# A change to a kernel

A Trainium2 kernel in Tile for eight cores. Each change is traced through the code before it is run; then its result is given, and at the end why.

## The inputs

From the reference program:

~~~python
kernel_name = 'mk_xattn_seq_d1_seqx_r4_c0a098'
~~~

The reference program's inputs, by name, type and shape, before any split over the cores:

~~~text
x: bfloat16 [2, 1024, 256]
ctx_768: bfloat16 [2, 154, 192]
L0_xattn_ln1_g: bfloat16 [256]
L0_xattn_ln1_b: bfloat16 [256]
L0_xattn_ln2_g: bfloat16 [256]
L0_xattn_ln2_b: bfloat16 [256]
L0_xattn_ln3_g: bfloat16 [256]
L0_xattn_ln3_b: bfloat16 [256]
L0_xattn_sa_wq: bfloat16 [256, 1024]
L0_xattn_sa_wk: bfloat16 [256, 1024]
L0_xattn_sa_wv: bfloat16 [256, 1024]
L0_xattn_sa_wo: bfloat16 [1024, 256]
L0_xattn_sa_bo: bfloat16 [256]
L0_xattn_ca_wq: bfloat16 [256, 1024]
L0_xattn_ca_wk: bfloat16 [192, 1024]
L0_xattn_ca_wv: bfloat16 [192, 1024]
L0_xattn_ca_wo: bfloat16 [1024, 256]
L0_xattn_ca_bo: bfloat16 [256]
L0_xattn_ff_w1: bfloat16 [256, 2048]
L0_xattn_ff_b1: bfloat16 [2048]
L0_xattn_ff_w2: bfloat16 [1024, 256]
L0_xattn_ff_b2: bfloat16 [256]
~~~

## The kernel

This version passes the check below. Lines that stand in the diff are not repeated here, as marked.

~~~python
import contextlib
import functools
import concourse.bass as bass
from concourse import masks, mybir
from concourse.kernels.custom_comms.operand import DstId, remote_transfer
from concourse.libnrt import (
    TRN2_NUM_CORES_PER_NODE,
    PhysicalAddress,
    get_dma_mask_from_physical,
    logical_to_physical_core_id,
)
BF = mybir.dt.bfloat16
F32 = mybir.dt.float32
ACT = mybir.ActivationFunctionType
ALU = mybir.AluOpType
NODE = TRN2_NUM_CORES_PER_NODE
CHIP = [list(range(8))]
EPS = 1e-5
NH = 16
VW = 65
KW = 512
CW = KW + 2 * 4 * VW
def input_shard_spec():
    return {
        "x": ("core_a", ("core_b", "hbm"), None),
        "ctx_768": ("core_a", None, None),
    }
@functools.cache
def phys_table(node):
    return tuple(logical_to_physical_core_id(lg, node, trn_type="TRN2") for lg in range(NODE))
@functools.cache
def routes(node, lg, targets):
    ps = phys_table(node)
    per = min(16, min(bin(get_dma_mask_from_physical(ps[lg], ps[t])).count("1") for t in targets)) // len(targets)
    taken, out = 0, []
    for t in targets:
        free = get_dma_mask_from_physical(ps[lg], ps[t]) & ~taken
        mine = [e for e in range(16) if free >> e & 1][:per]
        assert len(mine) == per
        m = sum(1 << e for e in mine)
        taken |= m
        out.append((t, m))
    return tuple(out)
def arms_n():
    return NODE if phys_table(0) == phys_table(1) else 4 * NODE
def send_to(node, lg, targets, sem, src, dst_of):
    ps = phys_table(node)
    res = []
    for t, m in routes(node, lg, targets):
        pa = PhysicalAddress.from_phys(ps[t])
        res.append(
            remote_transfer(
                dst_ids=[DstId(rid=pa.rid, pnc=pa.pnc)],
                dma_engine_mask=m,
                remote_sem=sem,
                src=src,
                dst=dst_of(t),
            )
        )
    return res
def kernel(tc, ins, outs):
# ... lines 62 to 106 stand in the diff
        nc.gpsimd.memset(neghalf[:], -0.5)
# ... lines 108 to 118 stand in the diff
            nc.vector.bn_aggr(out=mv[:], in_=st[:])
            ve = wp.tile([128, 1], F32, tag="ve", name="ve")
            nc.vector.tensor_scalar(out=ve[:], in0=mv[:, 1:2], scalar1=EPS, scalar2=None, op0=ALU.add)
            rs = wp.tile([128, 1], F32, tag="rs", name="rs")
            nc.gpsimd.tensor_tensor(out=rs[:], in0=ve[:], in1=neghalf[:], op=ALU.pow)
            xh = wp.tile([128, 256], BF, tag="xh", name="xh")
# ... lines 125 to 357 stand in the diff
~~~

## The check

Each version is built for the chip and then run in the instruction-level simulator with its race detector on. The run must end, and the outputs must be finite and agree with the reference within bounds. A version can fail by a data race, a semaphore race, a deadlock, NaN or inf, wrong values, a read of memory that it has not written, or a refusal by the build. The simulator fills memory that was never written with NaN and refuses most reads of bytes that still belong to an earlier tile. Tile gives a tile its slot at its first write; tiles of one tag take their slots in the order in which the code first writes them, while other ready work may be reordered; a deadlock over slots is found when the kernel is built. The race detector takes semaphore waits and drains, with what follows from them, as order. Queue order serves between TensorE's matmuls and transposes, except in the row-tile case below; on another engine it does not order a compute instruction's write after an earlier compute instruction's read, whatever the distance. It also counts as data races, when nothing orders them, two engines on one PSUM bank and 32-partition quadrant, reads included; two matmuls from different row tiles of one tiling mode into one bank and quadrant; and two Pool instructions in which different Q7 cores both read or both write the same 16 partitions, the cores being counted from each operand's start partition. A wait on an engine's compute instruction covers its earlier compute instructions. Most reads of SBUF or PSUM bytes last written under another tensor's name are refused, padding included.

## Change 1, to the kernel above

~~~diff
--- before.py
+++ after.py
@@ -62,45 +62,59 @@
     nc = tc.nc
     I = {k.replace("L0_xattn_", ""): v for k, v in ins.items()}
     out = outs[0]
+    SYNC = mybir.DependencyInfo(mybir.DependencyClass.Sync, mybir.DependencyReason.DATA)
+    ENG = mybir.EngineType
     with (
         tc.sbuf_pool(name="const", bufs=1) as cp,
         tc.sbuf_pool(name="work", bufs=3) as wp,
         tc.psum_pool(name="psc", bufs=2) as pss,
-        tc.psum_pool(name="psm", bufs=4) as psm,
+        tc.psum_pool(name="psa", bufs=2) as psa,
+        tc.psum_pool(name="psm", bufs=2) as psm,
         contextlib.ExitStack() as stack,
     ):
         x_sb = cp.tile([128, 2, 256], BF, name="x_sb")
         nc.sync.dma_start(out=x_sb[:], in_=I["x"].rearrange("o (t p) d -> p (o t) d", p=128))
-        vec = cp.tile([28, 128], BF, name="vec")
-        for i, n in enumerate(("ln1_g", "ln1_b", "ln2_g", "ln2_b", "ln3_g", "ln3_b")):
-            nc.scalar.dma_start(out=vec[2 * i : 2 * i + 2, :], in_=I[n].rearrange("(a b) -> a b", b=128))
-        nc.scalar.dma_start(out=vec[12:28, :], in_=I["ff_b1"].rearrange("(a b) -> a b", b=128))
-        wqkv = cp.tile([128, 4, 3, 2, 256], BF, name="wqkv")
-        for c in range(4):
-            for j, n in enumerate(("sa_wq", "sa_wk", "sa_wv")):
-                nc.sync.dma_start(
-                    out=wqkv[:, c, j],
-                    in_=I[n].rearrange("(k p) n -> p k n", p=128)[:, :, c * 256 : c * 256 + 256],
-                )
+        vec1 = cp.tile([4, 128], BF, name="vec1")
+        for i, n in enumerate(("ln1_g", "ln1_b")):
+            nc.scalar.dma_start(out=vec1[2 * i : 2 * i + 2, :], in_=I[n].rearrange("(a b) -> a b", b=128))
+        wqkv = cp.tile([128, 3, 2, 1024], BF, name="wqkv")
+        WQ = ("sa_wk", "sa_wq", "sa_wv")
+        for lo, hi in ((0, 256), (256, 1024)):
+            for j, n in enumerate(WQ):
+                nc.sync.dma_start(out=wqkv[:, j, :, lo:hi], in_=I[n].rearrange("(k p) n -> p k n", p=128)[:, :, lo:hi])
         ctx_sb = cp.tile([77, 2, 192], BF, name="ctx_sb")
-        nc.sync.dma_start(out=ctx_sb[:], in_=I["ctx_768"].rearrange("o (t p) d -> p (o t) d", p=77))
         cwk = cp.tile([96, 2, 1024], BF, name="cwk")
-        nc.sync.dma_start(out=cwk[:], in_=I["ca_wk"].rearrange("(k p) n -> p k n", p=96))
         cwv = cp.tile([96, 2, 1024], BF, name="cwv")
-        nc.sync.dma_start(out=cwv[:], in_=I["ca_wv"].rearrange("(k p) n -> p k n", p=96))
+        vec2 = cp.tile([24, 128], BF, name="vec2")
         bo = cp.tile([128, 3, 256], BF, name="bo")
-        for j, n in enumerate(("sa_bo", "ca_bo", "ff_b2")):
-            nc.sync.dma_start(out=bo[:, j], in_=I[n][:].unsqueeze(0).to_broadcast([128, 256]))
         wo = cp.tile([128, 8, 256], BF, name="wo")
-        nc.sync.dma_start(out=wo[:], in_=I["sa_wo"].rearrange("(k p) n -> p k n", p=128))
         cwq = cp.tile([128, 2, 1024], BF, name="cwq")
-        nc.sync.dma_start(out=cwq[:], in_=I["ca_wq"].rearrange("(k p) n -> p k n", p=128))
         cwo = cp.tile([128, 8, 256], BF, name="cwo")
-        nc.sync.dma_start(out=cwo[:], in_=I["ca_wo"].rearrange("(k p) n -> p k n", p=128))
         w1 = cp.tile([128, 2, 2048], BF, name="w1")
-        nc.sync.dma_start(out=w1[:], in_=I["ff_w1"].rearrange("(k p) n -> p k n", p=128))
         w2 = cp.tile([128, 8, 256], BF, name="w2")
-        nc.sync.dma_start(out=w2[:], in_=I["ff_w2"].rearrange("(k p) n -> p k n", p=128))
+        def late_loads(after):
+            dmas = [
+                (ctx_sb[:], I["ctx_768"].rearrange("o (t p) d -> p (o t) d", p=77)),
+                (cwk[:], I["ca_wk"].rearrange("(k p) n -> p k n", p=96)),
+                (cwv[:], I["ca_wv"].rearrange("(k p) n -> p k n", p=96)),
+            ]
+            for i, n in enumerate(("ln2_g", "ln2_b", "ln3_g", "ln3_b")):
+                dmas.append((vec2[2 * i : 2 * i + 2, :], I[n].rearrange("(a b) -> a b", b=128)))
+            dmas.append((vec2[8:24, :], I["ff_b1"].rearrange("(a b) -> a b", b=128)))
+            for j, n in enumerate(("sa_bo", "ca_bo", "ff_b2")):
+                dmas.append((bo[:, j], I[n][:].unsqueeze(0).to_broadcast([128, 256])))
+            dmas += [
+                (wo[:], I["sa_wo"].rearrange("(k p) n -> p k n", p=128)),
+                (cwq[:], I["ca_wq"].rearrange("(k p) n -> p k n", p=128)),
+                (cwo[:], I["ca_wo"].rearrange("(k p) n -> p k n", p=128)),
+                (w1[:], I["ff_w1"].rearrange("(k p) n -> p k n", p=128)),
+                (w2[:], I["ff_w2"].rearrange("(k p) n -> p k n", p=128)),
+            ]
+            for o, i in dmas:
+                d = nc.sync.dma_start(out=o, in_=i)
+                tc.add_manual_dep(d.ins, after.ins.name, SYNC, reason="after the exchange starts")
+        warm = cp.tile([128, 512], BF, name="warm")
+        nc.vector.memset(warm[:], 0.0)
         ident = cp.tile([128, 128], BF, name="ident")
         masks.make_identity(nc, ident[:])
         neghalf = cp.tile([128, 1], F32, name="neghalf")
@@ -108,11 +122,13 @@
         nc.scalar.preload_act_table(ACT.Exp)
         def ps1(shape, dt=F32):
             return psm.tile(shape, dt, tag="m", name="m")
-        vps = ps1([128, 28], BF)
-        nc.tensor.transpose(vps[:], vec[:], ident[0:28, 0:28])
-        vecT = cp.tile([128, 28], F32, name="vecT")
-        nc.vector.tensor_copy(out=vecT[:], in_=vps[:])
-        def layernorm_T(src, gi, hT, col):
+        def pacc():
+            return psa.tile([128, 512], F32, tag="acc", name="acc")
+        def psc():
+            return pss.tile([128, 2, 512], F32, tag="sc", name="sc")
+        vec1T = cp.tile([128, 4], F32, name="vec1T")
+        vec2T = cp.tile([128, 24], F32, name="vec2T")
+        def ln_stats(src, name):
             st = wp.tile([128, 6], F32, tag="st", name="st")
             nc.vector.bn_stats(out=st[:], in_=src)
             mv = wp.tile([128, 2], F32, tag="mv", name="mv")
@@ -125,233 +141,349 @@
             nc.vector.tensor_scalar(
                 out=xh[:], in0=src, scalar1=mv[:, 0:1], scalar2=rs[:], op0=ALU.subtract, op1=ALU.mult
             )
+            return xh
+        def ln_T(xh, g, b, hT, col, act=False):
             tp = ps1([128, 2, 128], BF)
             for k in range(2):
                 nc.tensor.transpose(tp[:, k], xh[:, k * 128 : k * 128 + 128], ident[:])
             for k in range(2):
-                nc.vector.tensor_scalar(
-                    out=hT[:, k, col : col + 128], in0=tp[:, k],
-                    scalar1=vecT[:, gi + k : gi + k + 1], scalar2=vecT[:, gi + 2 + k : gi + 3 + k],
-                    op0=ALU.mult, op1=ALU.add,
-                )
-        hT = cp.tile([128, 2, 256], BF, name="hT")
-        for t in range(2):
-            layernorm_T(x_sb[:, t], 0, hT, t * 128)
-        xb = cp.tile([128, 2, 256], F32, name="xb")
-        for t in range(2):
-            nc.gpsimd.tensor_tensor(out=xb[:, t], in0=x_sb[:, t], in1=bo[:, 0], op=ALU.add)
+                o = hT[:, k, col : col + 128]
+                if act:
+                    nc.scalar.activation(out=o, in_=tp[:, k], func=ACT.Identity, scale=g[:, k : k + 1], bias=b[:, k : k + 1])
+                else:
+                    nc.vector.tensor_scalar(out=o, in0=tp[:, k], scalar1=g[:, k : k + 1], scalar2=b[:, k : k + 1],
+                                            op0=ALU.mult, op1=ALU.add)
         qT = [cp.tile([128, 2, 256], BF, name=f"qT{c}") for c in range(4)]
         kv = [cp.tile([128, CW], BF, name=f"kv{c}") for c in range(4)]
         kvr = [cp.tile([128, 3, CW], BF, name=f"kvr{c}") for c in range(4)]
         gath = [cp.tile([128, 7, 256], BF, name=f"gath{t}") for t in range(2)]
+        hT = cp.tile([128, 2, 256], BF, name="hT")
         def kv_views(ap):
             kt = ap[:, 0:KW].rearrange("p (r n) -> p r n", r=2)
             va = ap[:, KW:CW].rearrange("p (t h e) -> p t h e", t=2, h=4)
             return kt, va
         for c in range(4):
-            kt, va = kv_views(kv[c])
-            nc.gpsimd.memset(va[:, :, :, 64:65], 1.0)
-        for t in range(2):
-            nc.gpsimd.memset(gath[t][:], 0.0)
-        def project(c):
-            kt, va = kv_views(kv[c])
-            kp = ps1([128, 2, 256])
+            nc.gpsimd.memset(kv_views(kv[c])[1][:, :, :, 64:65], 1.0)
+        v2 = cp.tile([77, 2, NH, VW], BF, name="v2")
+        nc.gpsimd.memset(v2[:, :, :, 64:65], 1.0)
+        def proj_k(c, j=0, dst=None, eng=None):
+            kp = ps1([128, 2, 256]) if j == 0 else pacc()[:].rearrange("p (r n) -> p r n", r=2)
             for r in range(2):
                 for k in range(2):
-                    nc.tensor.matmul(kp[:, r], lhsT=wqkv[:, c, 1, k, r * 128 : r * 128 + 128], rhs=hT[:, k],
+                    lo = c * 256 + r * 128
+                    nc.tensor.matmul(kp[:, r], lhsT=wqkv[:, j, k, lo : lo + 128], rhs=hT[:, k],
                                      start=(k == 0), stop=(k == 1))
-            nc.vector.tensor_copy(out=kt, in_=kp[:])
+            if j == 0:
+                nc.vector.tensor_copy(out=kv_views(kv[c])[0], in_=kp[:])
+            elif c == 0:
+                nc.scalar.copy(out=qT[c][:], in_=kp[:])
+            else:
+                nc.vector.tensor_copy(out=qT[c][:], in_=kp[:])
+        def proj_v(c):
+            va = kv_views(kv[c])[1]
             vp = ps1([128, 2, 256])
             for t in range(2):
                 for k in range(2):
-                    nc.tensor.matmul(vp[:, t], lhsT=hT[:, k, t * 128 : t * 128 + 128], rhs=wqkv[:, c, 2, k],
-                                     start=(k == 0), stop=(k == 1))
-            nc.scalar.copy(out=va[:, :, :, 0:64], in_=vp[:].rearrange("p t (h e) -> p t h e", h=4))
-            qp = ps1([128, 2, 256])
-            for r in range(2):
-                for k in range(2):
-                    nc.tensor.matmul(qp[:, r], lhsT=wqkv[:, c, 0, k, r * 128 : r * 128 + 128], rhs=hT[:, k],
-                                     start=(k == 0), stop=(k == 1))
-            nc.vector.tensor_copy(out=qT[c][:], in_=qp[:])
-        for c in range(4):
-            project(c)
-        cc = stack.enter_context(
-            tc.collective(replica_groups=CHIP, shared_outs=[k[:] for k in kvr + gath], sems=6)
-        )
-        if True:
-            for c in range(4):
-                for arm in tc.SwitchCoreId([mybir.EngineType.Pool], n=arms_n()):
-                    lg, node = arm.logical, arm.node_id_4 & 1
-                    base = lg - lg % 4
-                    targets = tuple(base + (lg + d) % 4 for d in (1, 2, 3))
-                    cc.remote_dma_fused(
-                        send_to(node, lg, targets, cc.sems[c].sem, kv[c][:],
-                                lambda t: kvr[c][:, (lg - t - 1) % 4])
-                    )
-                cc.wait_inc(cc.sems[c], 15, acquire=[kvr[c][:]])
+                    nc.tensor.matmul(vp[:, t], lhsT=hT[:, k, t * 128 : t * 128 + 128],
+                                     rhs=wqkv[:, 2, k, c * 256 : c * 256 + 256], start=(k == 0), stop=(k == 1))
+            src = vp[:].rearrange("p t (h e) -> p t h e", h=4)
+            if c == 0:
+                return nc.vector.tensor_copy(out=va[:, :, :, 0:64], in_=src)
+            return nc.scalar.copy(out=va[:, :, :, 0:64], in_=src)
         ctxT = cp.tile([96, 2, 154], BF, name="ctxT")
-        cps = ps1([96, 2, 2, 78], BF)
-        for k in range(2):
-            for t in range(2):
-                nc.tensor.transpose(cps[:, k, t, 0:77], ctx_sb[:, t, k * 96 : k * 96 + 96], ident[0:77, 0:77])
-        nc.vector.tensor_copy(out=ctxT[:].rearrange("p k (t n) -> p k t n", t=2), in_=cps[:, :, :, 0:77])
         k2T = cp.tile([128, 8, 154], BF, name="k2T")
-        for j0, n in ((0, 3), (3, 3), (6, 2)):
+        def f_vec2():
+            vps = ps1([128, 24], BF)
+            nc.tensor.transpose(vps[:], vec2[:], ident[0:24, 0:24])
+            nc.vector.tensor_copy(out=vec2T[:], in_=vps[:])
+        def f_ctxT():
+            cps = ps1([96, 2, 2, 78], BF)
+            for k in range(2):
+                for t in range(2):
+                    nc.tensor.transpose(cps[:, k, t, 0:77], ctx_sb[:, t, k * 96 : k * 96 + 96], ident[0:77, 0:77])
+            nc.vector.tensor_copy(out=ctxT[:].rearrange("p k (t n) -> p k t n", t=2), in_=cps[:, :, :, 0:77])
+        def f_k2(j0, n):
             kp = ps1([128, 3, 154])
             for j in range(n):
                 for k in range(2):
                     nc.tensor.matmul(kp[:, j], lhsT=cwk[:, k, (j0 + j) * 128 : (j0 + j) * 128 + 128],
                                      rhs=ctxT[:, k], start=(k == 0), stop=(k == 1))
             nc.vector.tensor_copy(out=k2T[:, j0 : j0 + n], in_=kp[:, 0:n])
-        v2 = cp.tile([77, 2, NH, VW], BF, name="v2")
-        nc.gpsimd.memset(v2[:, :, :, 64:65], 1.0)
-        for t in range(2):
-            for h in range(2):
-                vp = ps1([77, 512])
-                for k in range(2):
-                    nc.tensor.matmul(vp[:], lhsT=ctxT[:, k, t * 77 : t * 77 + 77], rhs=cwv[:, k, h * 512 : h * 512 + 512],
-                                     start=(k == 0), stop=(k == 1))
-                nc.vector.tensor_copy(out=v2[:, t, h * 8 : h * 8 + 8, 0:64],
-                                      in_=vp[:].rearrange("p (h e) -> p h e", e=64))
-        def finish_heads(acc, nheads, o_bf, oT, head0):
-            a = acc[:, 0 : nheads * VW].rearrange("p (h e) -> p h e", e=VW)
-            r = wp.tile([128, 4], F32, tag="r", name="r")
-            nc.vector.reciprocal(out=r[:, 0:nheads], in_=a[:, :, 64])
-            nc.vector.tensor_tensor(
-                out=o_bf[:, 0 : nheads * 64].rearrange("p (h e) -> p h e", e=64),
-                in0=a[:, :, 0:64],
-                in1=r[:, 0:nheads].unsqueeze(2).to_broadcast([128, nheads, 64]),
-                op=ALU.mult,
+        def f_v2(t, h):
+            vp = ps1([77, 512])
+            for k in range(2):
+                nc.tensor.matmul(vp[:], lhsT=ctxT[:, k, t * 77 : t * 77 + 77], rhs=cwv[:, k, h * 512 : h * 512 + 512],
+                                 start=(k == 0), stop=(k == 1))
+            nc.vector.tensor_copy(out=v2[:, t, h * 8 : h * 8 + 8, 0:64],
+                                  in_=vp[:].rearrange("p (h e) -> p h e", e=64))
+        class Chunk:
+            def __init__(self, qsel, ksel, vsel, part, oT, c):
+                self.q, self.k, self.v, self.part, self.oT, self.c = qsel, ksel, vsel, part, oT, c
+                self.acc = None
+                self.pts = {}
+            def qk(self, u, items):
+                n = len(items)
+                part = self.part
+                sc = psc()
+                for s, (r, kt) in enumerate(items):
+                    for hh in range(2):
+                        lo = hh * 64
+                        nc.tensor.matmul(sc[0:part, hh, s * 128 : s * 128 + 128],
+                                         lhsT=self.k(r, kt)[lo : lo + 64], rhs=self.q(r)[lo : lo + 64],
+                                         start=True, stop=True)
+                pt = wp.tile([128, 2, 512], BF, tag="pt", name="pt", bufs=12)
+                nc.scalar.activation(out=pt[0:part], in_=sc[0:part], func=ACT.Exp, scale=0.125)
+                self.pts[u] = (pt, items)
+            def pv(self, u, last=False):
+                first = self.acc is None
+                if first:
+                    self.acc = pacc()
+                pt, items = self.pts.pop(u)
+                for s, (r, kt) in enumerate(items):
+                    for hh in range(2):
+                        idx = r * 2 + hh
+                        nc.tensor.matmul(self.acc[:, idx * VW : idx * VW + VW],
+                                         lhsT=pt[0 : self.part, hh, s * 128 : s * 128 + 128], rhs=self.v(r, kt, hh),
+                                         start=first, stop=last and s >= len(items) - 2, skip_group_check=True)
+                        first = False
+            def norm(self):
+                a = self.acc[:, 0 : 4 * VW].rearrange("p (h e) -> p h e", e=VW)
+                rr = wp.tile([128, 4], F32, tag="r", name="r")
+                nc.vector.reciprocal(out=rr[:], in_=a[:, :, 64])
+                self.o = wp.tile([128, 256], BF, tag="o", name="o")
+                nc.vector.tensor_tensor(
+                    out=self.o[:].rearrange("p (h e) -> p h e", e=64), in0=a[:, :, 0:64],
+                    in1=rr[:].unsqueeze(2).to_broadcast([128, 4, 64]), op=ALU.mult,
+                )
+            def trans(self):
+                tp = ps1([128, 2, 128], BF)
+                for j in range(2):
+                    nc.tensor.transpose(tp[:, j], self.o[:, j * 128 : j * 128 + 128], ident[:])
+                nc.vector.tensor_copy(out=self.oT[:, 2 * self.c : 2 * self.c + 2], in_=tp[:])
+        def self_chunk(t, c, oT):
+            def src(kt):
+                return kv_views(kv[c][:] if kt < 2 else kvr[c][:, kt // 2 - 1])
+            return Chunk(
+                lambda r: qT[c][:, r, t * 128 : t * 128 + 128],
+                lambda r, kt: src(kt)[0][:, r, (kt % 2) * 128 : (kt % 2) * 128 + 128],
+                lambda r, kt, hh: src(kt)[1][:, kt % 2, r * 2 + hh],
+                128, oT, c,
             )
-            tp = ps1([128, 2, 128], BF)
-            for j in range(2):
-                nc.tensor.transpose(tp[:, j], o_bf[:, j * 128 : j * 128 + 128], ident[:])
-            nc.vector.tensor_copy(out=oT[:, head0 // 2 : head0 // 2 + 2], in_=tp[:])
-        def attend(items, part, accs, started, qsel, ksel, vsel):
-            n = len(items)
-            sc = pss.tile([128, 2, 512], F32, tag="sc", name="sc")
-            for s, (p, kt) in enumerate(items):
-                for hh in range(2):
-                    lo = hh * 64
-                    nc.tensor.matmul(sc[0:part, hh, s * 128 : s * 128 + 128],
-                                     lhsT=ksel(p, kt)[lo : lo + 64], rhs=qsel(p)[lo : lo + 64],
-                                     start=True, stop=True)
-            pt = wp.tile([128, 2, 512], BF, tag="pt", name="pt", bufs=4)
-            if n == 4:
-                nc.scalar.activation(out=pt[0:part], in_=sc[0:part], func=ACT.Exp, scale=0.125)
-            else:
-                nc.scalar.activation(out=pt[0:part, :, 0 : n * 128], in_=sc[0:part, :, 0 : n * 128], func=ACT.Exp, scale=0.125)
-            for s, (p, kt) in enumerate(items):
-                for hh in range(2):
-                    key, idx, last = accs[p][0], (p % 2) * 2 + hh, kt == accs[p][1]
-                    nc.tensor.matmul(key[:, idx * VW : idx * VW + VW],
-                                     lhsT=pt[0:part, hh, s * 128 : s * 128 + 128], rhs=vsel(p, kt, hh),
-                                     start=(id(key) not in started), stop=last, skip_group_check=True)
-                    started.add(id(key))
-        def self_attention(t, oT):
-            def qsel(p):
-                return qT[p // 2][:, p % 2, t * 128 : t * 128 + 128]
-            def src(p, kt):
-                c = p // 2
-                if kt < 2:
-                    return kv_views(kv[c])
-                return kv_views(kvr[c][:, kt // 2 - 1])
-            def ksel(p, kt):
-                return src(p, kt)[0][:, p % 2, (kt % 2) * 128 : (kt % 2) * 128 + 128]
-            def vsel(p, kt, hh):
-                return src(p, kt)[1][:, kt % 2, (p % 2) * 2 + hh]
-            for c in range(4):
-                acc = ps1([128, 512])
-                accs = {p: (acc, 7) for p in (2 * c, 2 * c + 1)}
-                started = set()
-                items = [(2 * c + r, kt) for kt in range(8) for r in range(2)]
-                for u in range(4):
-                    attend(items[4 * u : 4 * u + 4], 128, accs, started, qsel, ksel, vsel)
-                o_bf = wp.tile([128, 256], BF, tag="o", name="o")
-                finish_heads(acc, 4, o_bf, oT, 4 * c)
-        def cross_attention(t, q2T, oT):
-            def qsel(p):
-                return q2T[:, p]
-            def ksel(p, kt):
-                return k2T[:, p, kt * 77 : kt * 77 + 77]
-            def vsel(p, kt, hh):
-                return v2[:, kt, 2 * p + hh]
-            for c in range(4):
-                acc = ps1([128, 512])
-                accs = {p: (acc, 1) for p in (2 * c, 2 * c + 1)}
-                attend([(2 * c + r, kt) for kt in range(2) for r in range(2)], 77, accs, set(), qsel, ksel, vsel)
-                o_bf = wp.tile([128, 256], BF, tag="o", name="o")
-                finish_heads(acc, 4, o_bf, oT, 4 * c)
+        def cross_chunk(c, q2T, oT):
+            return Chunk(
+                lambda r: q2T[:, 2 * c + r],
+                lambda r, kt: k2T[:, 2 * c + r, kt * 77 : kt * 77 + 77],
+                lambda r, kt, hh: v2[:, kt, 4 * c + 2 * r + hh],
+                77, oT, c,
+            )
         def out_proj(oT, w, res, dst):
             ps = ps1([128, 256])
             for j in range(8):
                 nc.tensor.matmul(ps[:], lhsT=oT[:, j], rhs=w[:, j], start=(j == 0), stop=(j == 7))
             nc.vector.tensor_tensor(out=dst, in0=ps[:], in1=res, op=ALU.add)
-        def middle(t):
-            oT = wp.tile([128, 8, 128], BF, tag="oT", name="oT", bufs=2)
-            self_attention(t, oT)
-            x1 = wp.tile([128, 256], F32, tag="x1", name="x1", bufs=2)
-            out_proj(oT, wo, xb[:, t], x1[:])
-            x1b = wp.tile([128, 256], F32, tag="x1b", name="x1b", bufs=2)
-            nc.gpsimd.tensor_tensor(out=x1b[:], in0=x1[:], in1=bo[:, 1], op=ALU.add)
-            h2T = wp.tile([128, 2, 128], BF, tag="h2T", name="h2T", bufs=2)
-            layernorm_T(x1[:], 4, h2T, 0)
-            q2T = wp.tile([128, 8, 128], BF, tag="q2T", name="q2T", bufs=2)
-            for g in range(2):
-                qp = ps1([128, 4, 128])
+        def T(shape, dt, name):
+            return [cp.tile(shape, dt, name=f"{name}{t}") for t in range(2)]
+        xb, x1, x1b, x2, x2b = (T([128, 256], F32, n) for n in ("xb", "x1", "x1b", "x2", "x2b"))
+        oT, oT2, q2T, fT = (T([128, 8, 128], BF, n) for n in ("oT", "oT2", "q2T", "fT"))
+        h2T, h3T = (T([128, 2, 128], BF, n) for n in ("h2T", "h3T"))
+        y = T([128, 256], BF, "y")
+        ge = [cp.tile([128, 8, 128], F32, name=f"ge{t}") for t in range(2)]
+        def p_out1(t):
+            nc.gpsimd.tensor_tensor(out=xb[t][:], in0=x_sb[:, t], in1=bo[:, 0], op=ALU.add)
+            out_proj(oT[t], wo, xb[t][:], x1[t][:])
+        xh2, xh3 = {}, {}
+        def p_ln2a(t):
+            xh2[t] = ln_stats(x1[t][:], "2")
+            nc.gpsimd.tensor_tensor(out=x1b[t][:], in0=x1[t][:], in1=bo[:, 1], op=ALU.add)
+        def p_ln2b(t):
+            ln_T(xh2[t], vec2T[:, 0:2], vec2T[:, 2:4], h2T[t], 0)
+        def p_q2(t, g):
+            qp = ps1([128, 4, 128])
+            for j in range(4):
+                for k in range(2):
+                    nc.tensor.matmul(qp[:, j], lhsT=cwq[:, k, (4 * g + j) * 128 : (4 * g + j) * 128 + 128],
+                                     rhs=h2T[t][:, k], start=(k == 0), stop=(k == 1))
+            nc.vector.tensor_copy(out=q2T[t][:, 4 * g : 4 * g + 4], in_=qp[:])
+        def p_out2(t):
+            out_proj(oT2[t], cwo, x1b[t][:], x2[t][:])
+        def p_ln3a(t):
+            xh3[t] = ln_stats(x2[t][:], "3")
+            nc.gpsimd.tensor_tensor(out=x2b[t][:], in0=x2[t][:], in1=bo[:, 2], op=ALU.add)
+        def p_ln3b(t):
+            ln_T(xh3[t], vec2T[:, 4:6], vec2T[:, 6:8], h3T[t], 0)
+        fps = {}
+        def p_ff1(t, g):
+            ps = psc()
+            for half, off in ((0, 1024), (1, 0)):
                 for j in range(4):
+                    m = off + (4 * g + j) * 128
                     for k in range(2):
-                        nc.tensor.matmul(qp[:, j], lhsT=cwq[:, k, (4 * g + j) * 128 : (4 * g + j) * 128 + 128],
-                                         rhs=h2T[:, k], start=(k == 0), stop=(k == 1))
-                nc.vector.tensor_copy(out=q2T[:, 4 * g : 4 * g + 4], in_=qp[:])
-            oT2 = wp.tile([128, 8, 128], BF, tag="oT2", name="oT2", bufs=2)
-            cross_attention(t, q2T, oT2)
-            x2 = wp.tile([128, 256], F32, tag="x2", name="x2", bufs=2)
-            out_proj(oT2, cwo, x1b[:], x2[:])
-            x2b = wp.tile([128, 256], F32, tag="x2b", name="x2b", bufs=2)
-            nc.gpsimd.tensor_tensor(out=x2b[:], in0=x2[:], in1=bo[:, 2], op=ALU.add)
-            h3T = wp.tile([128, 2, 128], BF, tag="h3T", name="h3T", bufs=2)
-            layernorm_T(x2[:], 8, h3T, 0)
-            return x2b, h3T
-        def ffn(t, x2b, h3T):
-            fT = wp.tile([128, 8, 128], BF, tag="fT", name="fT", bufs=2)
-            for g in range(2):
-                gp = ps1([128, 4, 128])
-                ap = ps1([128, 4, 128])
-                for dst, off in ((gp, 1024), (ap, 0)):
-                    for j in range(4):
-                        m = off + (4 * g + j) * 128
-                        for k in range(2):
-                            nc.tensor.matmul(dst[:, j], lhsT=w1[:, k, m : m + 128], rhs=h3T[:, k],
-                                             start=(k == 0), stop=(k == 1))
-                ge = wp.tile([128, 4, 128], F32, tag="ge", name="ge", bufs=2)
-                for j in range(4):
-                    m = 4 * g + j
-                    nc.scalar.activation(out=ge[:, j], in_=gp[:, j], func=ACT.Gelu, bias=vecT[:, 20 + m : 21 + m])
-                    nc.vector.scalar_tensor_tensor(out=fT[:, m], in0=ap[:, j], scalar=vecT[:, 12 + m : 13 + m],
-                                                   in1=ge[:, j], op0=ALU.add, op1=ALU.mult)
+                        nc.tensor.matmul(ps[:, half, j * 128 : j * 128 + 128], lhsT=w1[:, k, m : m + 128],
+                                         rhs=h3T[t][:, k], start=(k == 0), stop=(k == 1))
+            fps[t, g] = ps
+        def p_gelu(t, g):
+            ps = fps[t, g]
+            for j in range(4):
+                m = 4 * g + j
+                nc.scalar.activation(out=ge[t][:, m], in_=ps[:, 0, j * 128 : j * 128 + 128], func=ACT.Gelu,
+                                     bias=vec2T[:, 16 + m : 17 + m])
+                nc.vector.scalar_tensor_tensor(out=fT[t][:, m], in0=ps[:, 1, j * 128 : j * 128 + 128],
+                                               scalar=vec2T[:, 8 + m : 9 + m], in1=ge[t][:, m],
+                                               op0=ALU.add, op1=ALU.mult)
+        def p_ff2(t):
             ps = ps1([128, 256])
             for m in range(8):
-                nc.tensor.matmul(ps[:], lhsT=fT[:, m], rhs=w2[:, m], start=(m == 0), stop=(m == 7))
-            y = cp.tile([128, 256], BF, name=f"y{t}")
-            nc.vector.tensor_tensor(out=y[:], in0=ps[:], in1=x2b[:], op=ALU.add)
-            return y
-        def gather(t, y):
-            if True:
-                for arm in tc.SwitchCoreId([mybir.EngineType.Pool], n=arms_n()):
-                    lg, node = arm.logical, arm.node_id_4 & 1
-                    r, root = lg % 8, lg - lg % 8
-                    if r:
+                nc.tensor.matmul(ps[:], lhsT=fT[t][:, m], rhs=w2[:, m], start=(m == 0), stop=(m == 7))
+            nc.vector.tensor_tensor(out=y[t][:], in0=ps[:], in1=x2b[t][:], op=ALU.add)
+        LOC = [(r, kt) for kt in range(2) for r in range(2)]
+        REM = [[(r, kt) for kt in (2 * i, 2 * i + 1) for r in range(2)] for i in (1, 2, 3)]
+        S = {(t, c): self_chunk(t, c, oT[t]) for t in range(2) for c in range(4)}
+        X = {(t, c): cross_chunk(c, q2T[t], oT2[t]) for t in range(2) for c in range(4)}
+        cc = stack.enter_context(
+            tc.collective(replica_groups=CHIP, shared_outs=[k[:] for k in kvr + gath], sems=6)
+        )
+        for t in range(2):
+            nc.gpsimd.memset(gath[t][:], 0.0)
+        order = tc.manual_schedule(engines={ENG.PE, ENG.Activation})
+        with order:
+            wps = psc()
+            for i in range(9):
+                nc.tensor.matmul(wps[:, 0], lhsT=warm[:, 0:128], rhs=warm[:], start=True, stop=True)
+            vps = ps1([128, 4], BF)
+            nc.tensor.transpose(vps[:], vec1[:], ident[0:4, 0:4])
+            nc.vector.tensor_copy(out=vec1T[:], in_=vps[:])
+            xh = [ln_stats(x_sb[:, t], "1") for t in range(2)]
+            ln_T(xh[0], vec1T[:, 0:2], vec1T[:, 2:4], hT, 0)
+            ln_T(xh[1], vec1T[:, 0:2], vec1T[:, 2:4], hT, 128, act=True)
+            gate = None
+            pend = []
+            for c in range(4):
+                for part in range(3):
+                    if part == 0:
+                        proj_k(c)
+                    elif part == 1:
+                        proj_k(c, 1)
+                    else:
+                        g = proj_v(c)
+                        if c == 2:
+                            gate = g
+                        pend += [(0, c), (1, c)]
+                    if part != 1 and (c or part == 2) and part != 2 and pend:
+                        k = pend.pop(0)
+                        S[k].qk(0, LOC)
+                    elif part == 2 and c and pend:
+                        k = pend.pop(0)
+                        S[k].qk(0, LOC)
+            for k in pend:
+                S[k].qk(0, LOC)
+        late_loads(gate)
+        for arm in tc.SwitchCoreId([ENG.Pool], n=arms_n()):
+            lg, node = arm.logical, arm.node_id_4 & 1
+            base = lg - lg % 4
+            targets = tuple(base + (lg + d) % 4 for d in (1, 2, 3))
+            for c in range(4):
+                cc.remote_dma_fused(
+                    send_to(node, lg, targets, cc.sems[c].sem, kv[c][:], lambda t: kvr[c][:, (lg - t - 1) % 4])
+                )
+        for c in range(4):
+            cc.wait_inc(cc.sems[c], 15, acquire=[kvr[c][:]])
+        fill0 = [f_ctxT, f_vec2] + [lambda j=j, n=n: f_k2(j, n) for j, n in ((0, 3), (3, 3), (6, 2))]
+        fill0 += [lambda t=t, h=h: f_v2(t, h) for t in range(2) for h in range(2)]
+        fill1 = [lambda: p_out1(0), lambda: p_ln2a(0), None, None, lambda: p_ln2b(0), lambda: p_q2(0, 0), lambda: p_q2(0, 1)]
+        fills = {(0, 1, 1): fill0, (1, 0, 2): fill1}
+        with tc.manual_schedule(engines={ENG.PE, ENG.Activation}):
+            units = [(t, c, u) for t in range(2) for c in range(4) for u in (1, 2, 3)]
+            queue = []
+            trans = []
+            def finish_unit(i):
+                t, c, u = units[i]
+                ch = S[t, c]
+                if u == 1:
+                    ch.pv(0)
+                ch.pv(u, last=(u == 3))
+                if u == 3:
+                    ch.norm()
+                    trans.append((i + 2, ch))
+                while trans and trans[0][0] <= i:
+                    trans.pop(0)[1].trans()
+            for i, (t, c, u) in enumerate(units):
+                S[t, c].qk(u, REM[u - 1])
+                queue += fills.pop((t, c, u), [])
+                if i >= 2:
+                    finish_unit(i - 2)
+                if queue:
+                    f = queue.pop(0)
+                    if f:
+                        f()
+            for f in queue:
+                if f:
+                    f()
+            X[0, 0].qk(0, LOC)
+            finish_unit(len(units) - 2)
+            X[0, 1].qk(0, LOC)
+            finish_unit(len(units) - 1)
+            def cross_done(t, c):
+                X[t, c].pv(0, last=True)
+                X[t, c].norm()
+            cross_done(0, 0)
+            X[0, 2].qk(0, LOC)
+            for _, ch in trans:
+                ch.trans()
+            p_out1(1)
+            p_ln2a(1)
+            cross_done(0, 1)
+            X[0, 3].qk(0, LOC)
+            X[0, 0].trans()
+            cross_done(0, 2)
+            X[0, 1].trans()
+            cross_done(0, 3)
+            X[0, 2].trans()
+            p_ln2b(1)
+            p_q2(1, 0)
+            p_q2(1, 1)
+            X[0, 3].trans()
+            X[1, 0].qk(0, LOC)
+            X[1, 1].qk(0, LOC)
+            p_out2(0)
+            p_ln3a(0)
+            cross_done(1, 0)
+            X[1, 2].qk(0, LOC)
+            cross_done(1, 1)
+            X[1, 3].qk(0, LOC)
+            X[1, 0].trans()
+            p_ln3b(0)
+            cross_done(1, 2)
+            X[1, 1].trans()
+            cross_done(1, 3)
+            p_ff1(0, 0)
+            p_gelu(0, 0)
+            X[1, 2].trans()
+            p_ff1(0, 1)
+            p_gelu(0, 1)
+            X[1, 3].trans()
+            p_out2(1)
+            p_ln3a(1)
+            p_ff2(0)
+            p_ln3b(1)
+            for g in range(2):
+                p_ff1(1, g)
+                p_gelu(1, g)
+            p_ff2(1)
+        def gather(t):
+            for arm in tc.SwitchCoreId([ENG.Pool], n=arms_n()):
+                lg, node = arm.logical, arm.node_id_4 & 1
+                r, root = lg % 8, lg - lg % 8
+                if r:
+                    for tt in t:
                         cc.remote_dma_fused(
-                            send_to(node, lg, (root,), cc.sems[4 + t].sem, y[:], lambda _: gath[t][:, r - 1])
+                            send_to(node, lg, (root,), cc.sems[4 + tt].sem, y[tt][:], lambda _: gath[tt][:, r - 1])
                         )
-                    else:
-                        cc.wait_entry_barrier(synchronizes=[gath[t][:]])
-                        cc.wait_inc(cc.sems[4 + t], 3 * 16 + 4 * 8, acquire=[gath[t][:]])
-            o = out.rearrange("b (c t p) d -> t p (b c) d", t=2, p=128)[t]
-            nc.sync.dma_start(out=o[:, 0], in_=y[:])
-            nc.sync.dma_start(out=o[:, 1:8], in_=gath[t][:])
-        mids = [middle(t) for t in range(2)]
-        ys = [ffn(t, *mids[t]) for t in range(2)]
-        for t in range(2):
-            gather(t, ys[t])
+                else:
+                    cc.wait_entry_barrier(synchronizes=[gath[tt][:] for tt in t])
+                    for tt in t:
+                        cc.wait_inc(cc.sems[4 + tt], 3 * 16 + 4 * 8, acquire=[gath[tt][:]])
+            for tt in t:
+                o = out.rearrange("b (c t p) d -> t p (b c) d", t=2, p=128)[tt]
+                nc.sync.dma_start(out=o[:, 0], in_=y[tt][:])
+                nc.sync.dma_start(out=o[:, 1:8], in_=gath[tt][:])
+        gather((0, 1))
~~~

### Trace

1. The diff, hunk by hunk, in order.
   - Pools: `psm` goes from 4 to 2 buffers, `psa` (2 buffers, tag `acc`) is new, and `pss` stays at 2.
   - Loads: `vec` becomes `vec1` (4 rows) and `vec2` (24 rows). `wqkv` becomes `[128, 3, 2, 1024]` in k, q, v order. Most weights move into `late_loads`, with a manual dependency on `gate`. `warm` is new.
   - LayerNorm splits into `ln_stats` and `ln_T`, the latter with a ScalarE variant.
   - Projections become `proj_k` and `proj_v`; the ctx work becomes `f_*` closures.
   - Attention becomes `Chunk` with `qk`, `pv`, `norm` and `trans`; `pt` gets 12 buffers.
   - `oT`, `x1` and similar become constant tiles per `t`.
   - `tc.collective` moves up, and the `gath` memsets now follow it.
   - Two `manual_schedule` blocks fix the PE and Activation order.
   - The kv sends share one switch, and so do the gathers.

2. PSUM space. `sc` is `[128, 2, 512]` F32, 4096 B or two banks; two buffers take 4. `acc` takes 2 and `m` takes 2, which makes 8 of 8. The largest `m` tiles are 2048 B (`[128, 4, 128]` F32), and `[128, 3, 154]` is 1848 B. It fits. SBUF growth is `pt` from 4 to 12 buffers of 2048 B (16 KiB) plus some tens of KiB of constants, well short of the limit.

3. Parameter rows. `vec1` has ln1_g in rows 0–1 and ln1_b in rows 2–3, matching `vec1T[:, 0:2]` and `[:, 2:4]`. `vec2` has ln2 in 0–3, ln3 in 4–7 and ff_b1 in 8–23. `8 + m` is the linear half and `16 + m` the gate half, as before with 12 and 20. `WQ` puts k at 0, q at 1 and v at 2; `proj_k(c)`, `proj_k(c, 1)` and `wqkv[:, 2, ...]` agree.

4. Is the Identity activation legal? Scale and bias are `[128, 1]` F32 SBUF columns, the input is PSUM and the output SBUF bf16. The Trainium skill's ScalarE page allows per-partition pointers for both. Closed.

5. Can `pt` deadlock under the fixed order? Eight local units are held after the projections: c=1 pops (0,0) and (1,0), c=2 pops (0,1) and (1,1), c=3 pops (0,2) and (1,2), and the tail takes (0,3) and (1,3). Units i=0, 1, 2 raise the count to 11. `finish_unit(0)` then frees two by `pv(0)` and `pv(1)`. At i=3 it goes 10 then 9, at i=5 it goes 10 then 8. The peak is 11 of 12.

6. `acc` and `o`. An accumulator is freed by `norm` before the chunk after next needs one. `o` has at most two outstanding tiles: S(1,3) with X(0,0), later X(0,0) with X(0,1), and so on; three buffers are enough.

7. Row tiles in `qk`. `hh` selects both the rows (`lo = hh * 64`) and the bank (`sc[0:part, hh, ...]`), so the two row tiles write different banks. `pv` starts only its first matmul in the bank; the other column ranges then find clear bits and overwrite. That is the sound idiom on the PSUM page of the Trainium skill.

8. Fill schedule against the producers of `oT`. The unit index is `t*12 + c*3 + (u-1)`. `fills = {(0, 1, 1): fill0, (1, 0, 2): fill1}` puts fill0 at index 3 and fill1 at index 13. `fill0` has 2 + 3 + 4 = 9 entries. One is popped per trip, so they run at i=3 to i=11. At i=12 the queue is empty.

9. Trip i=13: `queue += fills.pop((t, c, u), [])` adds fill1. `finish_unit(11)` then runs. Unit 11 is (0, 3, 3), the last of chunk S(0,3). It does `ch.norm()` and `trans.append((i + 2, ch))` with i=11, so the entry is (13, S(0,3)). The guard `trans[0][0] <= i` asks 13 <= 11, which is false. No transpose is issued.

10. The same trip then runs `f = queue.pop(0)`, the head of fill1, `p_out1(0)`. It calls `out_proj(oT[t], wo, ...)`, whose loop reads `oT[:, j]` for j=0 to 7. Which of these are written? `trans` writes `oT[:, 2*c : 2*c + 2]`. S(0,0) finished at unit 2 and was transposed in `finish_unit(4)`; S(0,1) at 5 and 7; S(0,2) at 8 and 10. That gives j=0 to 5. Slices 6 and 7 belong to c=3, transposed only in `finish_unit(13)`, at i=15.

11. Does another line write slices 6 and 7 of `oT[0]` earlier? `oT` comes from `T([128, 8, 128], BF, n)` in `cp`, with no memset. Only S(0,3) holds `oT[0]` with c=3. The two `None` entries of fill1 come after `p_ln2a(0)`, so they delay `p_ln2b(0)` and not `p_out1(0)`. Tile takes dependencies from the traced order: the late transpose copy becomes a write after that read, not its producer. `oT` has one buffer in its own name, so the bytes were never written at all. The read is certain on every schedule, on every core.

12. The collective. `tc.collective(... shared_outs=... gath ...)` is entered before `nc.gpsimd.memset(gath[t][:], 0.0)`; formerly the memsets came first. Could a peer's write into the root's `gath` be unordered with the memset? Cores 4–7 receive no kv from core 0, so only the entry barrier could order them. Where the ready signal is issued is not printed; this stays a possible race, and it would be met only at the gather.

13. `late_loads(gate)` comes before the first readers `f_ctxT`, `f_vec2` and `p_out1`, so those reads have producers. The kv counts are unchanged: 5 engines times 3 senders is 15.

14. Weighing. The read of `oT[0][:, 6:8]` at `p_out1(0)` happens mid-kernel, is certain and precedes the gather. A NaN report is the nearest alternative label. The forecast is a failure by a read of memory never written.

Verdict before the run: it reads memory that it has not written, or goes out of bounds (chance of passing: 4 in 100).

### Result

The version read memory that it had not written, or went out of bounds.

~~~text
concourse.bass_interp.WorkerFailure: Worker process crashed during simulation: 1 (exit code 1), 2 (exit code 1), 3 (exit code 1), 4 (exit code 1), 5 (exit code 1), 6 (exit code 1), 7 (exit code 1), 8 (exit code 1)
Worker 1 raised RuntimeError: Attempt to read data for sbuf tensor oT0_176 (id: 52) accessed memory that's uninitialized
(The other workers' errors are in this exception's `raised`, and on stderr.)
~~~

## Trying a fix

Steps 9 to 11 found it: tensor `oT_176` is likely `oT[0]`, read by `p_out1(0)` at trip 13 before S(0,3) writes slices 6 and 7 at trip 15. `fill1` must start at trip 15, which is key `(1, 1, 1)`, after `finish_unit(13)`.

~~~diff
--- before.py
+++ after.py
@@ -391,5 +391,5 @@
         fill0 += [lambda t=t, h=h: f_v2(t, h) for t in range(2) for h in range(2)]
         fill1 = [lambda: p_out1(0), lambda: p_ln2a(0), None, None, lambda: p_ln2b(0), lambda: p_q2(0, 0), lambda: p_q2(0, 1)]
-        fills = {(0, 1, 1): fill0, (1, 0, 2): fill1}
+        fills = {(0, 1, 1): fill0, (1, 1, 1): fill1}
         with tc.manual_schedule(engines={ENG.PE, ENG.Activation}):
             units = [(t, c, u) for t in range(2) for c in range(4) for u in (1, 2, 3)]
~~~

At trip 15 `finish_unit(13)` transposes S(0,3) before `p_out1(0)` is popped. The seven entries occupy trips 15 to 21, so `q2T[0]` is complete before `X[0, 0].qk`. No tile is added, and `p_out1(1)` and both `p_out2` calls already follow their transposes. The main risk is step 12: the `gath` memsets after `tc.collective` may race with a peer's gather write. Chance of passing: 66 in 100.

The patched version failed with a data race.

~~~text
concourse.bass_interp.WorkerRaceCondition: Worker process crashed during simulation: 1 (exit code 1)
Worker 1 raised bass_rust.RaceCondition: Multi-core race on gath0_155: prior op issued by core 0, current op issued by core 5 (detected on core 0)
WRITE(gath0_155) without proper synchronization with prior op WRITE(gath0_155) which is core 0 Pool instruction #14, but this WRITE is only synchronized with core 0 Pool instructions through #4.
Prior Instruction I-195 :  PL Memset wait:S[DMAHOSTGEN0_88]>=16 out=[dt.bfloat16@gath0_155_set:[[1792, 128], [1, 1792]]] mode=Const constant=0  layer=timed_kernel
[cut]
~~~

### A second try, on top of the first

The run shows the first cause was right and its patch closed it: no uninitialized `oT_176` read is reported, and a race it hid now shows. In the message, core 0's Pool instruction #14, `Memset` I-195, is the prior write of `gath0_155`. Core 5's write is the current one, ordered only through core 0's Pool #4. The rest is cut. The change moved the `gath` memsets below `tc.collective(...)`, so readiness is likely signalled before them. Cores 4 to 7 receive no kv from core 0, whose targets are 1 to 3, so nothing later orders their gather sends after the memset. The root's `wait_entry_barrier` does not hold those senders. The repair has to put both memsets before the collective is entered, as the earlier version did; `gath[1]` has the same slip. Deleting them would leave other cores' output reads unwritten.

~~~diff
--- before.py
+++ after.py
@@ -340,9 +340,9 @@
         S = {(t, c): self_chunk(t, c, oT[t]) for t in range(2) for c in range(4)}
         X = {(t, c): cross_chunk(c, q2T[t], oT2[t]) for t in range(2) for c in range(4)}
+        for t in range(2):
+            nc.gpsimd.memset(gath[t][:], 0.0)
         cc = stack.enter_context(
             tc.collective(replica_groups=CHIP, shared_outs=[k[:] for k in kvr + gath], sems=6)
         )
-        for t in range(2):
-            nc.gpsimd.memset(gath[t][:], 0.0)
         order = tc.manual_schedule(engines={ENG.PE, ENG.Activation})
         with order:
~~~

With both memsets traced before the collective, the ready signal follows them, and every peer's write into `gath` follows that signal, as in the version that passed. Both tiles are covered, and no count or space total changes. `kvr` has no local write before its sends. What remains is a fault past the point where core 0 stopped, in the gather or the final values; nothing in the code points to one. Chance of passing: 86 in 100.

The patched version passed the check.

The run confirms both repairs together: the fill key and the memset order pass the check; the patched version was not run on a chip. The patch cures both faults without extra order elsewhere. It gives up letting peers be told that core 0 is ready before its `gath` memsets finish, a small part of the change. The same move mends `gath[1]`, which no run reported separately. That the ready signal preceded the memsets was, as "likely" said, inferred. Both tries misquote the tensor of the first message as `oT_176`: it is `oT0_176`, and `name=f"{name}{t}"` makes that `oT[0]`.

## Why change 1 failed

Two rules decide the case. The first is the check's ban on unwritten reads: Tile orders accesses to the same bytes as traced and cannot move a later write of them ahead of a read. Before the change `self_attention` traced `finish_heads` for all four chunks before `middle` called `out_proj`, so every slice had its producer.

The second is that a peer's write must be ordered against the local write of the same bytes, here after it. Before the change the memsets stood ahead of `tc.collective`, so the order that a peer takes from core 0's readiness covered them. The first rerun showed that with the memsets below it this order stops short of them. The kv exchange adds none for cores 4 to 7, as it stays inside groups of four.

On the first fault a chip would compute wrong values too: TensorE would multiply whatever bytes lay there, and the sum would go into `x1[0]`.

The trace in hindsight. Steps 8 to 11 decided the verdict and hold on a recount, as does the `pt` peak of 11 of 12. Step 2 overstates one figure: most of the new constants were two-buffer work tiles before, so apart from `pt` the net growth is about 5 KiB (mainly `ge` and `warm`), not tens of KiB; its conclusion that SBUF suffices stands.

Step 12's doubt, the `gath` memsets after `tc.collective`, was left open by the first run, which stopped earlier. The rerun with only the fill key mended reported that race, and the patched version, with the memsets moved up, passed. The step placed it rightly at the gather and named the right cores; it was a second fault, hidden by the first.

To carry over. When a change interleaves work by hand through queues with delays, compute for each popped closure the trip at which every slice it reads is written, and compare the delay with the loop offset of the call that tests it. When it also moves a collective's entry, check that every local write of a shared buffer still comes before it, or that something else orders each peer's write of those bytes against it.
